# A change to a kernel

A Trainium2 kernel in raw Bass. Each change is traced through the code before it is run; then its result is given, and at the end why.

## The inputs

From the reference program:

~~~python
kernel_name = 'mk_xattn_ffn_d2_seqx_r4_c2a5bc'
~~~

The reference program's inputs, by name, type and shape:

~~~text
x: float32 [2, 1024, 256]
ctx_768: float32 [2, 77, 192]
mask_BxS2_bk0: bool [2, 77]
L0_xattn_ln_x_g: float32 [192]
L0_xattn_ln_x_b: float32 [192]
L0_xattn_ln_l_g: float32 [256]
L0_xattn_ln_l_b: float32 [256]
L0_xattn_qn_g: float32 [64]
L0_xattn_kn_g: float32 [64]
L0_xattn_Wq: float32 [256, 256]
L0_xattn_Wkv: float32 [512, 192]
L0_xattn_Wlkv: float32 [512, 256]
L0_xattn_Wo: float32 [256, 256]
L0_xattn_bo: float32 [256]
L0_ffn_W1: float32 [1024, 256]
L0_ffn_b1: float32 [1024]
L0_ffn_W2: float32 [256, 1024]
L0_ffn_b2: float32 [256]
L0_ffn_scale: float32 []
L1_xattn_Wq: float32 [256, 512]
L1_xattn_Wk: float32 [192, 512]
L1_xattn_Wv: float32 [192, 512]
L1_xattn_Wo: float32 [512, 256]
L1_xattn_bo: float32 [256]
L1_ffn_router_w: float32 [8, 256]
L1_ffn_w1: float32 [8, 256, 1024]
L1_ffn_b1: float32 [8, 1024]
L1_ffn_w2: float32 [8, 1024, 256]
L1_ffn_b2: float32 [8, 256]
~~~

## The kernel

This version passes the check below. Parts that the changes do not touch are left out, as marked.

~~~python
from contextlib import ExitStack
import concourse.bass as bass
from concourse import mybir
F32 = mybir.dt.float32
F32R = mybir.dt.float32r
BF16 = mybir.dt.bfloat16
I32 = mybir.dt.int32
U32 = mybir.dt.uint32
U8 = mybir.dt.uint8
ALU = mybir.AluOpType
ACT = mybir.ActivationFunctionType
AX = mybir.AxisListType
B, S, D, DC, SC = 2, 1024, 256, 192, 77
NT = B * S // 128
# ... lines 15 to 18 left out
NE = 8
CAP = 257
NEG = -1.0e30
# ... lines 22 to 28 stand in the diff
SIDE_RATE = (1.0, 1.4, 1.4, 1.0, 1.0, 1.0, 1.0, 1.0)
def f(ap):
    return ap.bitcast(F32)
def merge(main, *sides):
    owed = [0.0] * len(sides)
    for _ in main:
        for i, (side, per) in enumerate(sides):
            owed[i] += per
            while owed[i] >= 1.0:
                owed[i] -= 1.0
                next(side, None)
def both(*streams):
    for s_ in streams:
        yield from s_
def spaced(*streams):
    for s_ in streams:
        yield from s_
        yield
def drain(*streams):
    for s_ in both(*streams):
        pass
def steps(stream, n):
    for _ in range(n):
        next(stream, None)
def idle(n):
    for _ in range(n):
# ... lines 55 to 65 stand in the diff
            return root.enter_context(nc.semaphore(name))
        ps = root.enter_context(nc.psum_tensor("ps", [128, 8, 512], F32))
        bank = [ps[:, i, :] for i in range(8)]
# ... lines 69 to 142 left out
        HALVES = [(wqk, wqk_in, slice(0, 256)), (wv, wv_in, slice(0, 256)), (wqk, wqk_in, slice(256, 512)), (wo, wo_in, slice(0, 256))]
# ... lines 144 to 165 left out
        xf = s3("xf", [128, 2, 512])
        yr = s3("yr", [128, 4, D])
# ... lines 168 to 176 left out
        yr2 = s3("yr2", [128, 4, D])
        xf2 = s3("xf2", [128, 2, 512])
# ... lines 179 to 181 left out
        sC = Arena(sc_at)
        sc = sC("sc", [128, NT, NE])
        ss = sC("ss", [128, 2, NT])
        tri = sC("tri", [128, 2, 128], BF16)
        same = sC("same", [128, 128], BF16)
        ones = sC("ones", [128, 128])
        io = sC("io", [128, 128], I32)
        cj = sC("cj", [128, 10], I32)
# ... lines 190 to 196 stand in the diff
        sW = Arena(wr_at)
        wr = [sW(f"wr{j}", [128, 2048]) for j in range(2)]
        scb = sc[:, :, :].rearrange("p (b t) e -> p b t e", b=B)
        s4 = Arena(R0.at)
        mk = s4("mk", [128, 2, 128])
        mkb = s4("mkb", [128, 3, NT, NE], BF16)
# ... lines 203 to 205 left out
        pos = s4("pos", [128, NT, NE])
# ... lines 207 to 209 left out
        oh = [s4(f"oh{b}", [128, 8, 128], BF16) for b in range(B)]
        bv = [s4(f"bv{i}", [128, NT, 3, 5], BF16) for i in range(2)]
        idx = s4("idx", [128, NE, 5], U32)
        gate = s4("gate", [128, NE, 5])
# ... lines 214 to 217 left out
        he = [s4(f"he{i}", [128, 8, 516], F32R) for i in range(2)]
        het = [s4(f"het{i}", [128, 516]) for i in range(2)]
        ye = [s4(f"ye{i}", [128, 5, D]) for i in range(2)]
# ... lines 221 to 231 stand in the diff
        d_ln = sem("d_ln")
        d_wqk = sem("d_wqk")
        d_wv = sem("d_wv")
# ... lines 235 to 240 left out
        d_lrow = [sem(f"d_lrow{b}") for b in range(B)]
# ... lines 242 to 244 left out
        d_yd = sem("d_yd")
# ... lines 246 to 268 left out
        g_vals = sem("g_vals")
# ... lines 270 to 292 left out
        p_rT = sem("p_rT")
        p_rl = sem("p_rl")
        p_repT = sem("p_repT")
        p_sel = sem("p_sel")
        p_ix = sem("p_ix")
# ... lines 298 to 329 left out
        v_rnd = sem("v_rnd")
# ... lines 331 to 334 left out
        v_sc = sem("v_sc")
        v_rep = sem("v_rep")
        v_sel = sem("v_sel")
# ... lines 338 to 343 stand in the diff
        v_wh = sem("v_wh")
        v_ye = sem("v_ye")
# ... lines 346 to 364 left out
        a_xf = sem("a_xf")
# ... lines 366 to 374 left out
        def tensor_program(pe):
            busy = [None] * 8
# ... lines 377 to 379 left out
            def clear(b):
                if busy[b]:
                    pe.wait_ge(*busy[b])
                    busy[b] = None
# ... lines 384 to 646 left out
            def values_out(banks):
                for b in range(B):
# ... lines 649 to 662 left out
                    for j, c0 in enumerate((0, 2, 4)):
# ... lines 664 to 667 left out
                        for c in range(c0, min(c0 + 2, 5)):
                            M = 128 if c < 4 else 104
# ... lines 670 to 682 left out
            def scores(n):
# ... lines 684 to 691 left out
                for u in range(2):
                    w_ = slice(308 * u, 308 * u + 308)
# ... lines 694 to 697 left out
            def product(n):
                b, T, m = n // 8, PT1[n % 2], 1 + n % 2
                K = [128, 128, 128, 128, 104]
                clear(m)
                pe.wait_ge(v_pT, n + 1)
                if n == 0:
                    pe.wait_ge(v_vw, 6)
                three(bank[m][:, 0:256], [((T[0][0:K[c], c, :], T[1][0:K[c], c, :]),
                                           (VW[0][0:K[c], b, c, :], VW[1][0:K[c], b, c, :])) for c in range(5)]).then_inc(p_pv, 1)
                busy[m] = (v_x1, n + 1)
            def attention1(g):
                if g == 0:
                    scores(0)
                    warm(7, 12)
                    scores(1)
                    warm(7, 7)
                    yield
                    yield
                for t in range(4):
                    n = 4 * g + t
                    if n + 2 < NT:
                        scores(n + 2)
                    yield
                    clear(6)
                    clear(7)
                    pe.wait_ge(g_pb, n + 1)
                    o = ps[:, 6:8, :].rearrange("p u n -> p (u n)")
                    for c in range(5):
                        op = pe.transpose(o[:, 128 * c:128 * c + 128], Pb[n % 3][:, 128 * c:128 * c + 128], ident[:, :])
                    op.then_inc(p_pT, 1)
                    busy[6] = busy[7] = (v_pT, n + 1)
                    yield
                    if n:
                        product(n - 1)
                        yield
                    yield
                if g == 3:
                    product(NT - 1)
            def route_norm(r):
                yield from idle(3)
            def route_pick(r, turn, lb, rb):
                t0, n = ROUTE[r]
                pe.wait_ge(a_z, 4 + r + 1)
# ... lines 741 to 758 stand in the diff
                if r == 0:
                    pe.wait_ge(d_rt, 48)
                pe.wait_ge(a_xf, turns(r))
                for t in range(n):
                    for k in range(2):
                        op = pe.matmul(bank[lb][:, 8 * t:8 * t + 8], turned(r, k, t), rw[:, k, :], start=k == 0, stop=k == 1)
                op.then_inc(p_rl, 1)
                busy[lb] = (v_lg, r + 1)
                yield
                yield
                if r >= 2:
                    clear(rb)
                    pe.wait_ge(v_rep, r + 1)
                    for i in range(n):
                        op = pe.transpose(bank[rb][:, 128 * i:128 * i + 128],
                                          rep[:, (t0 + i) % 8, :, :, :].rearrange("p r b e -> p (r b e)"), ident[:, :])
                    op.then_inc(p_repT, 1)
                    busy[rb] = (a_scT, r - 1)
                yield
# ... lines 778 to 833 left out
            sd = both(sd, queries(0, q_))
# ... lines 835 to 838 left out
            merge(attention1(0), (sd, 0.6))
            drain(sd)
            for g in range(1, 3):
                qs = queries(g + 1, q_)
# ... lines 843 to 851 stand in the diff
                    warm(1, 12)
                pe.wait_ge(v_sel, n + 1)
# ... lines 854 to 859 left out
            def prefix(m, src):
# ... lines 861 to 879 left out
            for m in (4, 5, 6):
                busy[m] = (v_sel, 11 + 4)
            def index(ex, lead=7, apart=3):
                yield from idle(lead)
                for b in range(B):
                    if b:
                        yield from idle(apart)
                    if b == 0:
                        clear(2)
                    pe.wait_ge(v_oh, 2 * ex + b + 1)
                    for t in range(8):
                        op = pe.matmul(bank[2][:, 15 * b:15 * b + 15], oh[b][:, t, :],
                                       bv[ex % 2][:, 8 * b + t, :, :].rearrange("p s v -> p (s v)"), start=t == 0, stop=t == 7)
                    op.then_inc(p_ix, 1)
                    yield
                busy[2] = (v_gate, ex + 1)
                yield
            def gathered(ex):
                g = gt[ex % 2]
                n = 0
                for c, ss_ in ((0, (0, 1, 4)), (1, (2, 3))):
                    for k in range(2):
                        m = 2 + k
                        clear(m)
# ... lines 904 to 912 left out
            def rows_out(ex, k0, banks):
                for b_, ss_ in banks:
                    clear(b_)
                    for i, s in enumerate(ss_):
                        c0, M = COLS[s]
                        for dc in range(2):
                            op = pe.transpose(bank[b_][0:M, 256 * i + 128 * dc:256 * i + 128 * dc + 128], yT[:, dc, c0:c0 + M],
                                              ident[:, :])
                    op.then_inc(p_yT, 1)
# ... lines 922 to 928 stand in the diff
                gT = GT[ex % 2]
                bk, cs = 4 + 2 * (m % 2) + c, slice(258 * c, 258 * c + 258)
                clear(bk)
                w_ = [slice(1024 * k + 128 * m, 1024 * k + 128 * m + 128) for k in range(2)]
                op = three(bank[bk][:, 0:258], [((wh1[0][:, w_[k]], wh1[1][:, w_[k]]), (gT[0][:, k, cs], gT[1][:, k, cs]))
                                                for k in range(2)])
                busy[bk] = (a_g, 32 + 8 * ex + m + 1)
# ... lines 936 to 995 left out
        def vector_program(v):
            made = {"st": 0}
            def step(op):
                op.then_inc(v_st, 1)
                made["st"] += 1
            def settle():
                v.wait_ge(v_st, made["st"])
            def norm(k, src, n0, n, P=128, twice=False):
# ... lines 1004 to 1015 left out
                v.tensor_scalar(rs[0:P, n0:n0 + n], mv[0:P, n0:n0 + n, 1], scale, eps, ALU.mult, ALU.add).then_inc(v_var, 1)
# ... lines 1017 to 1037 left out
            def split(g):
                for k in range(2):
# ... lines 1040 to 1045 left out
                    v.tensor_tensor(lo, tsp[k][:, :], f(hi), ALU.subtract).then_inc(v_xt, 1)
                    yield
            def ctx(b):
# ... lines 1049 to 1055 left out
                v.tensor_tensor(zc, zc, gc[:, 1, :], ALU.add).then_inc(v_cz, 1)
# ... lines 1057 to 1070 left out
            def proj(b, p, with_v):
# ... lines 1072 to 1078 left out
                def normed(gi):
                    v.wait_ge(g_rq, 4 * P + 2 * gi + 2)
                    if gi == 0 and P:
                        v.wait_ge(p_ht, 8 * P)
                    v.tensor_tensor(qkn[:, 4 * gi:4 * gi + 4, :, :, :].rearrange("p t h a d -> p (t h) a d"),
                                    qkr[gi][:, :, :].rearrange("p t (h d) -> p (t h) d", d=DH).unsqueeze(2).to_broadcast([128, 16, 2, DH]),
                                    ssq[:, 2, gi, :].unsqueeze(2).unsqueeze(3).to_broadcast([128, 16, 2, DH]),
                                    ALU.mult).then_inc(v_qkn, 1)
# ... lines 1087 to 1098 left out
            def head(b, h, pick):
                H, n = 4 * b + h, 0
                for gi in range(2):
# ... lines 1102 to 1105 left out
                    v.tensor_tensor(QB[0:64, h, c], bank[m][0:64, :], f(QA[0:64, h, c]), ALU.subtract).then_inc(v_qb, 1)
# ... lines 1107 to 1176 left out
            def lnf_centre(g):
# ... lines 1178 to 1187 left out
                if g % 2 == 0:
# ... lines 1189 to 1192 left out
                    v.tensor_tensor(yl, yb[0][0:17, 0, :], f(yh), ALU.subtract).then_inc(v_lr, 1)
# ... lines 1194 to 1202 left out
            def lower(call, k, half_, m):
                hi, lo = (xt[j][:, k, 512 * half_:512 * half_ + 512] for j in range(2))
                v.wait_ge(a_xt, 2 * (call - 4) + k + 1)
                v.tensor_tensor(lo, bank[m], f(hi), ALU.subtract).then_inc(v_xt, 1)
            def w1_lora(b, pick):
                for n in range(4):
# ... lines 1209 to 1218 left out
                    v.scalar_tensor_tensor(tsp[1 - n % 2][:, :], bank[pick(n)], scl[:, 0:1], w1[:, k, 512 * a:512 * a + 512],
                                           ALU.mult, ALU.add).then_inc(v_we, 1)
# ... lines 1221 to 1245 left out
            def ffn1(g):
                H = hT[g % 2]
                for m in range(8):
# ... lines 1249 to 1253 left out
                    if m % 2 == 0:
                        v.wait_ge(a_hT, rounded(False, g, m))
                        v.tensor_tensor(H[1][:, m, :], htmp[m % 3][:, :], f(H[0][:, m, :]), ALU.subtract).then_inc(v_hT, 1)
                    yield
            def ffn2(g, banks):
                for t in range(4):
# ... lines 1260 to 1264 left out
                    v.tensor_tensor(xs, bank[banks[t % 2]][:, 0:256], xs, ALU.add).then_inc(v_y, 1)
# ... lines 1266 to 1268 left out
            def keys_values(pick):
# ... lines 1270 to 1277 left out
                for n in range(8):
# ... lines 1279 to 1281 left out
                    v.tensor_tensor(WK[1][:, b, k, c], bank[pick(n)][:, 0:308], f(WK[0][:, b, k, c]), ALU.subtract).then_inc(v_wk, 1)
                    yield
            def values_out(banks):
# ... lines 1285 to 1287 left out
                for b in range(B):
# ... lines 1289 to 1294 left out
                    for j, c0 in enumerate((0, 2, 4)):
                        n, M = min(c0 + 2, 5) - c0, 128 if c0 < 4 else 104
                        v.wait_ge(a_vw, 3 * b + j + 1)
                        v.tensor_tensor(VW[1][0:M, b, c0:c0 + n, :],
                                        bank[banks[(1 + j) % 2]][0:M, 0:256 * n].rearrange("p (c n) -> p c n", c=n),
                                        f(VW[0][0:M, b, c0:c0 + n, :]), ALU.subtract).then_inc(v_vw, 1)
                        yield
            def moments(n0, n):
# ... lines 1303 to 1308 left out
                v.tensor_scalar(rs[:, n0:n0 + n], mv[:, n0:n0 + n, 1], 1.0, 1e-5, ALU.mult, ALU.add).then_inc(v_var, 1)
# ... lines 1310 to 1316 left out
            def scores(n):
# ... lines 1318 to 1324 left out
                v.tensor_tensor(Pb[n % 3][:, 0:616].rearrange("p (u h s) -> p u h s", u=2, h=4), pin,
                                sv.unsqueeze(3).to_broadcast([128, 2, 4, SC]), ALU.subtract).then_inc(v_sub, 1)
            def normed(n):
                v.wait_ge(a_exp, 144 + n + 1)
                step(v.tensor_reduce(sm[:, n % 3, 1, :], Pb[n % 3][:, 0:616].rearrange("p (h s) -> p h s", h=H1), AX.X, ALU.add))
                settle()
                v.reciprocal(sm[:, n % 3, 2, :], sm[:, n % 3, 1, :]).then_inc(v_rec, 1)
            def product(n):
                v.wait_ge(p_pv, 144 + n + 1)
                if n % 4 == 0:
                    v.wait_ge(a_z, n // 4 + 1)
                v.tensor_tensor(x[:, n, :], bank[1 + n % 2][:, 0:256], x[:, n, :], ALU.add).then_inc(v_x1, 1)
                v.wait_ge(v_x1, n + 1)
                step(v.bn_stats(stats[:, n, :], x[:, n, :]))
            def attention1(g):
                if g == 0:
                    scores(0)
                    scores(1)
                    yield
                    normed(0)
                    normed(1)
                    yield
                src = ps[:, 6:8, :].rearrange("p u n -> p (u n)")[:, 0:640].rearrange("p (c n) -> p c n", c=5)
                for t in range(4):
                    n = 4 * g + t
                    if n + 2 < NT:
                        scores(n + 2)
                    yield
# ... lines 1353 to 1364 stand in the diff
                t0, n = ROUTE[r]
# ... lines 1366 to 1384 stand in the diff
                wide = ss[:, 0, ts].unsqueeze(2).to_broadcast([128, n, NE])
                v.wait_ge(p_rl, r + 1)
                step(v.tensor_reduce(ss[:, 0, ts], lv, AX.X, ALU.max))
                settle()
                v.tensor_tensor(ls, lv, wide, ALU.subtract).then_inc(v_lg, 1)
                yield
                v.wait_ge(a_el, r + 1)
                step(v.tensor_reduce(ss[:, 1, ts], ls, AX.X, ALU.add))
                settle()
                step(v.reciprocal(ss[:, 0, ts], ss[:, 1, ts]))
                settle()
                v.tensor_tensor(s4_, ls, wide, ALU.mult).then_inc(v_sc, 1)
                v.wait_ge(v_sc, r + 1)
                v.tensor_copy(rep[:, t0 % 8:t0 % 8 + n, :, t0 // 8, :],
                              s4_.unsqueeze(2).to_broadcast([128, n, 8, NE])).then_inc(v_rep, 1)
                yield
# ... lines 1401 to 1469 left out
            sd, ns_ = both(sd, queries(0, q_)), both(idle(2), norm_n(2))
# ... lines 1471 to 1473 left out
            sd, cs_ = queries(1, q_), constants()
            merge(attention1(0), (sd, 0.6), (cs_, 0.5))
# ... lines 1476 to 1487 stand in the diff
            step(v.tensor_copy(dj[:, 9:10], cj[:, 9:10]))
            settle()
# ... lines 1490 to 1494 left out
            for n in range(10):
# ... lines 1496 to 1502 left out
                v.scalar_tensor_tensor(C_, bank[6][:, 0:1].bitcast(I32), 27 - 3 * n, Q_, ALU.logical_shift_left,
                                       ALU.bitwise_xor).then_inc(v_rnd, 1)
                v.wait_ge(v_rnd, n + 1)
# ... lines 1506 to 1523 left out
            v.tensor_tensor(mkb[:, 2], mkb[:, 2], mkb[:, 0], ALU.add).then_inc(v_sel, 1)
# ... lines 1525 to 1527 left out
            v.tensor_scalar(posf, posf, 1.0, None, ALU.subtract).then_inc(v_sel, 1)
# ... lines 1529 to 1532 left out
            v.tensor_tensor(blk[:, :, :, 1], past[:, :, :], blk[:, :, :, 2], ALU.subtract)
            v.tensor_scalar(blk[:, :, :, 0], past[:, :, :], -1.0, 1.0, ALU.mult, ALU.add)
            step(v.scalar_tensor_tensor(place[:, :, :], past[:, :, :], -128.0, pos[:, :, :], ALU.mult, ALU.add))
            settle()
            for b in range(B):
                ts = slice(8 * b, 8 * b + 8)
                op = v.scalar_tensor_tensor(place[:, ts, :], blk[:, ts, :, 2], b - 128.0, place[:, ts, :], ALU.mult, ALU.add)
# ... lines 1540 to 1546 stand in the diff
                v.tensor_tensor(bv[ex % 2][:, :, :, :], vals[:, :, ex, 0:5].unsqueeze(2).to_broadcast([128, NT, 3, 5]),
                                blk[:, :, ex, :].unsqueeze(3).to_broadcast([128, NT, 3, 5]), ALU.mult)
                for b in range(B):
                    ts = slice(8 * b, 8 * b + 8)
                    if ex:
                        v.wait_ge(p_ix, 2 * (ex - 1) + b + 1)
                    v.tensor_tensor(oh[b][:, :, :], slots[:, :].unsqueeze(1).to_broadcast([128, 8, 128]),
# ... lines 1554 to 1564 stand in the diff
                yield
            def gathered(ex):
                gT = GT[ex % 2]
                for n in range(4):
                    c, k = divmod(n, 2)
                    w_ = 258 if c == 0 else 256
                    cs = slice(258 * c, 258 * c + w_)
                    v.wait_ge(a_gT, 4 * ex + n + 1)
                    v.tensor_tensor(gT[1][:, k, cs], bank[2 + k][:, 0:w_], f(gT[0][:, k, cs]), ALU.subtract).then_inc(v_gT, 1)
                    yield
            def rows_out(ex, banks):
                if ex >= 2 and banks[0][0] == 6:
                    v.wait_ge(d_scat, 80 * (ex - 1))
                v.wait_ge(v_gate, ex + 1)
                for n, (b_, ss_) in enumerate(banks):
                    v.wait_ge(p_yT, 3 * ex + {6: 1, 7: 2, 0: 3}[b_])
                    for i, s in enumerate(ss_):
                        M = COLS[s][1]
# ... lines 1583 to 1588 left out
            for ex in range(NE):
                side_ = both(gathered(ex + 1) if ex + 1 < NE else idle(0), index(ex + 2) if ex + 2 < NE else idle(0))
                for m in range(8):
# ... lines 1592 to 1599 left out
                    v.tensor_tensor(he[1][:, m, :], het[m % 2][:, :], f(he[0][:, m, :]), ALU.subtract).then_inc(v_he, 1)
                    next(second, None)
                for n_ in range(4):
                    next(side_, None)
                    next(side_, None)
                    if n_ == 0 and ex + 1 < NE:
                        v.wait_ge(a_wh, 2 + 6 * ex + 1)
                        v.tensor_tensor(wh1[1][:, 0:1024], wr[0][:, 0:1024], f(wh1[0][:, 0:1024]), ALU.subtract).then_inc(v_wh, 1)
# ... lines 1608 to 1612 left out
                if ex + 1 < NE:
                    w2n, c = wh2[(ex + 1) % 2], slice(1024, 2048)
                    v.wait_ge(a_wh, 2 + 6 * ex + 6)
                    v.tensor_tensor(w2n[1][:, c], wr[1][:, c], f(w2n[0][:, c]), ALU.subtract).then_inc(v_wh, 1)
            rows_out(NE - 1, ((0, (2, 3)),))
        def scalar_program(a):
# ... lines 1619 to 1621 left out
            def copy(dst, src, scale=1.0):
                return a.activation(dst, src, ACT.Copy, scale=scale)
# ... lines 1624 to 1633 left out
            def ctx(b, m):
# ... lines 1635 to 1638 left out
                copy(ctxT[0:64, 1, 0:SC], bank[m][0:64, 128:128 + SC]).then_inc(a_cT, 1)
# ... lines 1640 to 1644 left out
                copy(VA[b][0:SC, 8, :, 0:64], bank[m][0:SC, 256:512].rearrange("p (h d) -> p h d", h=H0)).then_inc(a_vc, 1)
                yield
                yield
            def proj(b, p, pick, with_v):
                P, n = 2 * b + p, 0
                for gi in range(2):
                    for t in range(4):
# ... lines 1652 to 1661 left out
                        if with_v:
# ... lines 1663 to 1666 left out
                            copy(VA[b][:, i, :, 0:64], bank[m][:, 0:256].rearrange("p (h d) -> p h d", h=H0)).then_inc(a_v, 1)
                        yield
                    yield
            def values(pick):
                for i in range(8):
                    a.wait_ge(p_v, i + 1)
                    copy(VA[0][:, i, :, 0:64], bank[pick(i)][:, 0:256].rearrange("p (h d) -> p h d", h=H0)).then_inc(a_v, 1)
                    yield
            def head(b, h, pick):
                H, n = 4 * b + h, 0
                for gi in range(2):
# ... lines 1678 to 1683 left out
                    copy(QA[:, h, c], bank[m]).then_inc(a_qa, 1)
# ... lines 1685 to 1691 left out
                    copy(KB[0:64, h, c], bank[m][0:64, :], gg[0:64, 2:3]).then_inc(a_kb, 1)
# ... lines 1693 to 1696 left out
            def outputs(b, tiles, pick):
                for qt in tiles:
# ... lines 1699 to 1702 left out
                    copy(OT[0][n % 2][:, :], bank[pick(0)][:, 0:256]).then_inc(a_oh, 1)
# ... lines 1704 to 1717 left out
            def upper(call, k, half_, m):
                a.wait_ge(p_xt, 2 * call + k + 1)
                copy(xt[0][:, k, 512 * half_:512 * half_ + 512], bank[m]).then_inc(a_xt, 1)
# ... lines 1721 to 1729 left out
            def w1_lora(b):
                for n in range(4):
# ... lines 1732 to 1735 left out
                    copy(w1e[0][:, k, c], tsp[1 - n % 2][:, :]).then_inc(a_we, 1)
                    yield
            def w2_lora(b, gaps=(1, 0, 1, 0)):
                for k in range(2):
                    for r in (1, 3):
# ... lines 1741 to 1745 left out
                        copy(w2e[0][:, kt - 2:kt + 1:2, :], tsp[r // 2][:, :].rearrange("p (r n) -> p r n", r=2)).then_inc(a_w2e, 1)
                        yield
            def ffn1(g, banks):
                H = hT[g % 2]
                for m in range(8):
# ... lines 1751 to 1759 left out
                    if m not in ROUND_V[g]:
                        a.wait_ge(a_g, 8 * g + m + 1)
                        copy(H[0][:, m, :], htmp[m % 3][:, :]).then_inc(a_hT, 1)
                    yield
            def keys_values(pick):
                yield from idle(6)
                a.wait_ge(g_hT, 16)
                for n in range(8):
                    b, k, c = n // 4, n // 2 % 2, slice(308 * (n % 2), 308 * (n % 2) + 308)
                    a.wait_ge(p_wk, n + 1)
                    copy(WK[0][:, b, k, c], bank[pick(n)][:, 0:308]).then_inc(a_wk, 1)
# ... lines 1771 to 1802 left out
            def attention1(g):
                if g == 0:
                    exps(0)
                    exps(1)
                    yield
                    yield
                src = ps[:, 6:8, :].rearrange("p u n -> p (u n)")[:, 0:640].rearrange("p (c n) -> p c n", c=5)
                for t in range(4):
                    n = 4 * g + t
                    yield
                    a.wait_ge(p_pT, n + 1)
                    if n >= 2:
                        a.wait_ge(p_pv, 144 + n - 1)
                    copy(PT1[n % 2][0][:, :, :], src).then_inc(a_pT, 1)
                    if n + 2 < NT:
                        exps(n + 2)
                    yield
                    if n:
                        yield
                    yield
            def route_norm(r):
# ... lines 1824 to 1852 stand in the diff
                ls = lg[:, t0:t0 + n, :]
                a.wait_ge(v_lg, r + 1)
                a.activation(ls, ls, ACT.Exp).then_inc(a_el, 1)
                yield
                if r >= 2:
                    c = 128 * (t0 - 8)
                    a.wait_ge(p_repT, r - 1)
                    copy(scT[:, c:c + 128 * n], bank[rb][:, 0:128 * n]).then_inc(a_scT, 1)
                yield
            two = lambda n: n % 2
            def upper_weights(i):
                w_, w_in, c = HALVES[i]
                copy(w_[0][:, :, c], w_in[:, :, c]).then_inc(a_whi, 1)
# ... lines 1866 to 1910 left out
            sd, vw_ = both(sd, queries(0, q_)), values_out((1, 2))
# ... lines 1912 to 1914 left out
            merge(attention1(0), (sd, 0.6), (ns_, 0.8))
            drain(sd, ns_)
            for g in range(1, 3):
                qs = queries(g + 1, q_)
                ns_ = norm_n(3) if g == 1 else idle(0)
# ... lines 1920 to 1928 stand in the diff
                    w_ = 258 if c == 0 else 256
                    a.wait_ge(p_gT, 4 * ex + n + 1)
                    if ex >= 2 and n == 0:
                        a.wait_ge(p_h, 32 + 8 * (ex - 2) + 8)
                    copy(GT[ex % 2][0][:, k, 258 * c:258 * c + w_], bank[2 + k][:, 0:w_]).then_inc(a_gT, 1)
                    yield
            a.wait_ge(d_yd, 80)
            a.wait_ge(v_rep, 5)
            for j, w_ in enumerate((wh1, wh2[0])):
                a.wait_ge(d_we[j], 16)
                copy(w_[0][:, :], wr[j][:, :]).then_inc(a_wh, 1)
            drain(gathered(0))
            for ex in range(NE):
                side_ = gathered(ex + 1) if ex + 1 < NE else idle(0)
                for m in range(8):
# ... lines 1944 to 1952 left out
                    if m % 4 != 3:
# ... lines 1954 to 1956 left out
                        copy(he[0][:, m, :], het[m % 2][:, :]).then_inc(a_he, 1)
                for s in range(4):
                    next(side_, None)
                    next(side_, None)
                    if ex + 1 < NE and s < 3:
# ... lines 1962 to 1969 left out
                        for i in range(2):
                            if s == 0:
                                c = slice(1024 * i, 1024 * i + 1024)
                                copy(wh1[0][:, c], wr[0][:, c]).then_inc(a_wh, 1)
                            else:
                                c = slice(1024 * (s - 1) + 512 * i, 1024 * (s - 1) + 512 * i + 512)
                                copy(w2n[:, c], wr[1][:, c]).then_inc(a_wh, 1)
# ... lines 1977 to 1985 left out
        def gpsimd_program(g_):
            made = {"st": 0}
            def step(op):
                op.then_inc(g_st, 1)
                made["st"] += 1
            def settle():
                g_.wait_ge(g_st, made["st"])
# ... lines 1993 to 1995 left out
            def add_bias(g):
                g_.wait_ge(v_z, g + 1)
                g_.tensor_tensor(x[:, 4 * g:4 * g + 4, :], x[:, 4 * g:4 * g + 4, :],
                                 row0[:, :].unsqueeze(1).to_broadcast([128, 4, D]), ALU.add).then_inc(g_bo, 1)
            def add_row(g):
                g_.tensor_tensor(x[:, 4 * g:4 * g + 4, :], x[:, 4 * g:4 * g + 4, :],
                                 row2[:, :].unsqueeze(1).to_broadcast([128, 4, D]), ALU.add).then_inc(g_row, 1)
# ... lines 2003 to 2022 left out
            def w1_lora(b):
                for n in range(4):
                    k, c = n // 2, slice(512 * (n % 2), 512 * (n % 2) + 512)
                    g_.wait_ge(a_we, 4 * b + n + 1)
                    g_.tensor_tensor(w1e[1][:, k, c], tsp[1 - n % 2][:, :], f(w1e[0][:, k, c]), ALU.subtract).then_inc(g_w1e, 1)
            def w2_lora(b):
                for k in range(2):
                    yield
                    for r in (1, 3):
                        w_ = slice(2 * r + k - 2, 2 * r + k + 1, 2)
                        g_.wait_ge(a_w2e, 4 * b + 2 * k + r // 2 + 1)
                        g_.tensor_tensor(w2e[1][:, w_, :], tsp[r // 2][:, :].rearrange("p (r n) -> p r n", r=2), f(w2e[0][:, w_, :]),
                                         ALU.subtract).then_inc(g_w2e, 1)
                        yield
            def ffn1(g):
                H = hT[g % 2]
                for m in range(8):
                    if m % 2:
# ... lines 2041 to 2044 left out
                        g_.tensor_tensor(H[1][:, m, :], htmp[m % 3][:, :], f(H[0][:, m, :]), ALU.subtract).then_inc(g_hT, 1)
# ... lines 2046 to 2053 left out
            def normed(n):
                pbh = Pb[n % 3][:, 0:616].rearrange("p (h s) -> p h s", h=H1)
                g_.wait_ge(v_rec, n + 1)
                g_.tensor_tensor(pbh, pbh, sm[:, n % 3, 2, :].unsqueeze(2).to_broadcast([128, H1, SC]), ALU.mult).then_inc(g_pb, 1)
            def attention1(g):
                if g == 0:
                    yield
                    normed(0)
                    normed(1)
                    yield
                for t in range(4):
                    n = 4 * g + t
                    yield
                    yield
                    if n:
                        yield
                    if n + 2 < NT:
                        normed(n + 2)
                    yield
            def constants():
# ... lines 2074 to 2092 left out
                step(g_.iota(io[:, :], [[128, NT], [0, NE]], base=0, channel_multiplier=0))
                settle()
                step(g_.tensor_copy(vals[:, :, :, 0].rearrange("p t e -> p (t e)"), io[:, :]))
                settle()
                step(g_.iota(io[:, :], [[0, 128]], base=0, channel_multiplier=1))
                settle()
                step(g_.tensor_copy(vals[:, :, :, 1].rearrange("p t e -> p (t e)"), io[:, :]))
# ... lines 2100 to 2125 stand in the diff
            g_.memset(one[:, SC:128], 0.0).then_inc(g_one, 1)
            g_.wait_ge(g_one, 1)
            g_.memset(one[:, 0:SC], 1.0).then_inc(g_one, 1)
# ... lines 2129 to 2140 left out
            def lower_weights(i):
                w_, w_in, c = HALVES[i]
                g_.wait_ge(a_whi, i + 1)
                g_.tensor_tensor(w_[1][:, :, c], w_in[:, :, c], f(w_[0][:, :, c]), ALU.subtract).then_inc(g_wlo, 1)
# ... lines 2145 to 2211 left out
                step(g_.memset(pb[:, 616:640], 0.0))
            drain(norm_n(3))
            cs_ = constants()
# ... lines 2215 to 2226 stand in the diff
                op = g_.memset(f(gT[:, :, 514:516]), 0.0)
            for g in gt:
                op = g_.memset(g[:, 4, :], 0.0)
            op.then_inc(g_gz, 1)
            for j, w_ in enumerate((wh1, wh2[0])):
                for i in range(4):
                    c = slice(512 * i, 512 * i + 512)
                    g_.wait_ge(v_rnd, 4 * j + i + 1)
                    if i == 0:
# ... lines 2236 to 2241 stand in the diff
            g_.wait_ge(d_out, 80)
            def scatter(ex, k):
                s_ = LEAVE[k]
                M = COLS[s_][1]
# ... lines 2246 to 2248 left out
                g_.indirect_dma_start(out, bass.IndirectOffsetOnAxis(ap=idx[0:M, ex, s_:s_ + 1], axis=0),
                                      ye[ex % 2][0:M, s_, :], None, compute_op=ALU.add).then_inc(d_scat, 16)
            for ex in range(NE):
                if ex + 1 < NE:
                    c = slice(1024, 2048)
                    g_.wait_ge(a_wh, 2 + 6 * ex + 2)
                    g_.tensor_tensor(wh1[1][:, c], wr[0][:, c], f(wh1[0][:, c]), ALU.subtract).then_inc(g_wh, 1)
# ... lines 2256 to 2258 left out
                if ex + 1 < NE:
                    w2n = wh2[(ex + 1) % 2]
                    for i in range(2):
                        c = slice(512 * i, 512 * i + 512)
                        g_.wait_ge(a_wh, 2 + 6 * ex + 2 + i + 1)
                        g_.tensor_tensor(w2n[1][:, c], wr[1][:, c], f(w2n[0][:, c]), ALU.subtract).then_inc(g_wh, 1)
# ... lines 2265 to 2272 left out
        def sync_program(sp):
# ... lines 2274 to 2350 left out
            for j in range(2):
                fetch_w(0, j)
# ... lines 2353 to 2359 stand in the diff
            for j in range(2):
                sp.wait_ge(a_wh, j + 1)
# ... lines 2362 to 2383 left out
    I = {k: np.asarray(v) for k, v in inputs.items()}
# ... lines 2385 to 2426 left out
~~~

## The check

Each version is built for the chip and then run in the instruction-level simulator with its race detector on. The run must end, and the outputs must be finite and agree with the reference within bounds. A version can fail by a data race, a semaphore race, a deadlock, NaN or inf, wrong values, a read of memory that it has not written, or a refusal by the build. The simulator fills memory that was never written with NaN and refuses most reads of bytes that still belong to an earlier tile.

## Change 1, to the kernel above

~~~diff
--- before.py
+++ after.py
@@ -22,7 +22,7 @@
 SIZE = {F32: 4, F32R: 4, I32: 4, U32: 4, BF16: 2, U8: 1}
 HEADS = [(b, h) for b in range(B) for h in range(H0)]
 COLS = [(0, 128), (128, 128), (258, 128), (386, 128), (256, 2)]
-ROUTE = [(0, 4), (4, 4), (8, 4), (12, 2), (14, 2)]
+ROUTE = [(0, 4), (4, 4), (8, 3), (11, 3), (14, 2)]
 LEAVE = (0, 1, 4, 2, 3)
 MAX_AT = (4, 6, 7, 9, 10, 12, 13, 15)
 ROUND_V = ((1, 5), (1, 5), (1, 5), (1, 5))
@@ -55,11 +55,10 @@
         yield
 def rounded(on_v, g, m):
     return sum((m_ in ROUND_V[g_]) == on_v for g_ in range(g + 1) for m_ in range(8 if g_ < g else m + 1))
-def last_routes(p2, n4, p3, p4):
-    drain(n4)
-    for stream in (p2, p2, p3, p4, p3, p3, p4, p4, p2, p3, p3, p4, p4):
+def some(stream, n):
+    for _ in range(n):
         next(stream, None)
-    drain(p2, p3, p4)
+        yield
 def build(nc, A, out, y_dram):
     with ExitStack() as root:
         def sem(name):
@@ -190,7 +189,7 @@
         dj = sC("dj", [128, 13], I32)
         slots = sC("slots", [128, 128], BF16)
         vals = sC("vals", [128, NT, NE, 6], BF16)
-        gres = sC("gres", [128, 2, 4, NE])
+        gres = sC("gres", [128, 2, 8, NE])
         rep = sC("rep", [128, 8, 8, B, NE])
         scT = sC("scT", [128, 1024])
         assert sC.at <= wr_at
@@ -221,11 +220,11 @@
         yT = s4("yT", [128, 2, 516])
         assert s4.at <= sc_at
         def normed_tile(r, i):
-            return yr[:, i, :] if r < 3 else yr2[:, 2 * (r - 3) + i, :]
+            return yr2[:, i, :] if r == 3 else yr[:, i, :]
         def turned(r, k, i):
-            return xf[:, k, 128 * i:128 * i + 128] if r < 3 else xf2[:, k, 256 * (r - 3) + 128 * i:256 * (r - 3) + 128 * i + 128]
+            return (xf2 if r == 3 else xf)[:, k, 128 * i:128 * i + 128]
         def turns(r):
-            return 2 * r + 2 if r < 3 else r + 4
+            return 2 * r + 2 if r < 4 else 9
         yd = y_dram.rearrange("(t p) d -> p t d", p=128)
         od = out.rearrange("(t p) d -> p t d", p=128)
         d_x = [sem(f"d_x{g}") for g in range(4)]
@@ -338,6 +337,7 @@
         v_cnd = sem("v_cnd")
         v_oh = sem("v_oh")
         v_idx = sem("v_idx")
+        v_ix0 = sem("v_ix0")
         v_gate = sem("v_gate")
         v_gT = sem("v_gT")
         v_he = sem("v_he")
@@ -741,18 +741,18 @@
                 pe.wait_ge(v_z, 8 + r + 1)
                 for k in range(2):
                     m = turn[k % len(turn)]
-                    c0 = 0 if r < 3 else 256 * k
-                    if r < 3 or k == 0:
+                    c0 = 0 if r < 4 else 256 * k
+                    if r < 4 or k == 0:
                         clear(m)
                     for t in range(n):
                         op = pe.transpose(bank[m][:, c0 + 128 * t:c0 + 128 * t + 128],
                                           normed_tile(r, t)[:, 128 * k:128 * k + 128], ident[:, :])
-                    if r < 3 or k:
+                    if r < 4 or k:
                         op.then_inc(p_rT, 1)
-                        busy[m] = (a_xf, turns(r) - 1 + k if r < 3 else turns(r))
-                    if r < 3:
-                        yield
-                if r >= 3:
+                        busy[m] = (a_xf, turns(r) - 1 + k if r < 4 else turns(r))
+                    if r < 4:
+                        yield
+                if r == 4:
                     yield
                     yield
                 clear(lb)
@@ -843,9 +843,15 @@
                 rs_ = both(idle(6 if g == 1 else 3), route_norm(g - 1), idle(3 if g == 1 else 6), route_pick(g - 1, (0,), 0, 0))
                 merge(attention1(g), (qs, 0.6), (rs_, 1.0))
                 drain(qs, rs_)
-            rs_ = both(idle(3), route_norm(2), idle(8), route_pick(2, (0, 3), 0, 3))
-            merge(attention1(3), (rs_, 1.0), (both(idle(12), route_norm(3)), 1.0))
-            last_routes(rs_, route_norm(4), route_pick(3, (4,), 7, 4), route_pick(4, (5,), 6, 5))
+            p2, p3, p4 = route_pick(2, (0, 3), 0, 3), route_pick(3, (4, 5), 7, 4), route_pick(4, (1,), 6, 5)
+            merge(attention1(3), (both(idle(6), some(p2, 2)), 1.0))
+            steps(p3, 2)
+            steps(p2, 1)
+            steps(p3, 1)
+            steps(p4, 2)
+            steps(p2, 2)
+            steps(p4, 1)
+            drain(p3, p4, p2)
             clear(6)
             for n in range(10):
                 if n >= 6:
@@ -922,7 +928,7 @@
                     k0 += len(ss_)
                     busy[b_] = (v_ye, 5 * ex + k0)
             warm(1, 30)
-            pe.wait_ge(g_vals, 5)
+            pe.wait_ge(g_vals, 3)
             drain(index(0))
             warm(1, 46)
             def first_layer(ex, m, c):
@@ -1353,12 +1359,21 @@
                     v.wait_ge(a_pT, n + 1)
                     v.tensor_tensor(PT1[n % 2][1][:, :, :], src, f(PT1[n % 2][0][:, :, :]), ALU.subtract).then_inc(v_pT, 1)
                     yield
+                    if n == NT - 3:
+                        normed(n + 2)
+                        yield
+                        yield
+                        continue
+                    if n == NT - 2:
+                        product(n - 2)
+                        yield
                     if n:
                         product(n - 1)
                         yield
                     if n + 2 < NT:
                         normed(n + 2)
-                    yield
+                    if n != NT - 2:
+                        yield
                 if g == 3:
                     product(NT - 1)
             def route_norm(r):
@@ -1366,19 +1381,20 @@
                 moments(t0, n)
                 yield
                 v.wait_ge(g_rstd, NORM["r", r])
-                if 0 < r < 3:
-                    v.wait_ge(p_rT, 2 * r)
-                    v.wait_ge(d_yd, 16 * r)
+                if r in (1, 2, 4):
+                    v.wait_ge(p_rT, 2 * min(r, 3))
+                    v.wait_ge(d_yd, 16 * min(r, 3))
                 for i in range(1, n, 2):
                     op = centred(normed_tile(r, i), x[:, t0 + i, :], t0 + i)
-                    if i == n - 1:
+                    if i + 2 >= n:
                         op.then_inc(v_z, 1)
                     yield
-                if n == 2:
+                if n < 4:
                     yield
             def route_pick(r, lb):
                 t0, n = ROUTE[r]
-                yield from idle(3)
+                if r < 2:
+                    yield from idle(3)
                 ts = slice(t0, t0 + n)
                 lv = bank[lb][:, 0:8 * n].rearrange("p (t e) -> p t e", t=n)
                 ls, s4_ = lg[:, ts, :], sc[:, ts, :]
@@ -1476,12 +1492,15 @@
             drain(sd, cs_)
             for g in range(1, 3):
                 qs = queries(g + 1, q_)
-                rs_ = both(idle(6 if g == 1 else 3), route_norm(g - 1), idle(3 if g == 1 else 6), route_pick(g - 1, 0))
+                rs_ = both(idle(6 if g == 1 else 2), route_norm(g - 1), idle(3 if g == 1 else 7), route_pick(g - 1, 0))
                 merge(attention1(g), (qs, 0.6), (rs_, 1.0))
                 drain(qs, rs_)
-            rs_ = both(idle(3), route_norm(2), idle(8), route_pick(2, 0))
-            merge(attention1(3), (rs_, 1.0), (both(idle(12), route_norm(3)), 1.0))
-            last_routes(rs_, route_norm(4), route_pick(3, 7), route_pick(4, 6))
+            p2, p3, p4 = route_pick(2, 0), route_pick(3, 7), route_pick(4, 6)
+            merge(attention1(3), (both(idle(1), route_norm(2)), 1.0), (both(idle(12), route_norm(3)), 1.0))
+            drain(route_norm(4))
+            steps(p2, 1)
+            steps(p3, 1)
+            drain(p2, p3, p4)
             C_, Q_ = (cnd[:, i:i + 1] for i in range(2))
             v.wait_ge(v_con, 2)
             v.tensor_tensor(dj[:, 0:9], cj[:, 0:9], cj[:, 1:10], ALU.bitwise_xor)
@@ -1540,7 +1559,7 @@
             step(op)
             settle()
             v.wait_ge(g_con, 8)
-            v.wait_ge(g_vals, 5)
+            v.wait_ge(g_vals, 3)
             def index(ex, after=7):
                 if ex >= 2:
                     v.wait_ge(p_ix, 2 * (ex - 2) + 2)
@@ -1554,11 +1573,18 @@
                                     place[:, ts, ex].unsqueeze(2).to_broadcast([128, 8, 128]), ALU.is_equal).then_inc(v_oh, 1)
                     yield
                 yield from idle(after)
-                v.wait_ge(p_ix, 2 * ex + 2)
                 w_ = bank[2][:, 0:30].rearrange("p (b s v) -> p b s v", b=B, s=3)
                 to_i, to_g = (a_[:, ex, 0:4].rearrange("p (b s) -> p b s", b=B) for a_ in (idx, gate))
+                if ex == 0:
+                    v.wait_ge(p_ix, 1)
+                    with nc.allow_low_precision(reason="small integers"):
+                        v.tensor_reduce(to_i[:, 0], w_[:, 0, 0:2, 0:2], AX.X, ALU.add).then_inc(v_ix0, 1)
+                v.wait_ge(p_ix, 2 * ex + 2)
                 with nc.allow_low_precision(reason="small integers"):
-                    v.tensor_reduce(to_i, w_[:, :, 0:2, 0:2], AX.X, ALU.add)
+                    if ex:
+                        v.tensor_reduce(to_i, w_[:, :, 0:2, 0:2], AX.X, ALU.add)
+                    else:
+                        v.tensor_reduce(to_i[:, 1], w_[:, 1, 0:2, 0:2], AX.X, ALU.add)
                     v.tensor_reduce(idx[0:2, ex, 4:5], w_[0:2, :, 2, 0:2], AX.XY, ALU.add).then_inc(v_idx, 1)
                 v.tensor_reduce(to_g, w_[:, :, 0:2, 2:5], AX.X, ALU.add)
                 v.tensor_reduce(gate[0:2, ex, 4:5], w_[0:2, :, 2, 2:5], AX.XY, ALU.add).then_inc(v_gate, 1)
@@ -1824,29 +1850,29 @@
                 t0, n = ROUTE[r]
                 yield
                 a.wait_ge(g_nmr, 4 + r + 1)
-                if 0 < r < 3:
-                    a.wait_ge(p_rT, 2 * r)
-                    a.wait_ge(d_yd, 16 * r)
+                if r in (1, 2, 4):
+                    a.wait_ge(p_rT, 2 * min(r, 3))
+                    a.wait_ge(d_yd, 16 * min(r, 3))
                 for i in range(0, n, 2):
                     op = normal(normed_tile(r, i), t0 + i)
-                    if i == n - 2:
+                    if i + 2 >= n:
                         op.then_inc(a_z, 1)
                     yield
                 if n == 2:
                     yield
             def route_pick(r, turn, rb):
                 t0, n = ROUTE[r]
-                if r < 3:
+                if r < 4:
                     for k in range(2):
                         a.wait_ge(p_rT, 2 * r + k + 1)
-                        if r and k == 0:
+                        if 0 < r < 3 and k == 0:
                             a.wait_ge(p_rl, r)
-                        copy(xf[:, k, :], bank[turn[k % len(turn)]]).then_inc(a_xf, 1)
+                        copy((xf2 if r == 3 else xf)[:, k, 0:128 * n], bank[turn[k % len(turn)]][:, 0:128 * n]).then_inc(a_xf, 1)
                         yield
                 else:
                     a.wait_ge(p_rT, turns(r))
-                    copy(xf2[:, :, 256 * (r - 3):256 * (r - 3) + 256],
-                         bank[turn[0]].rearrange("p (k n) -> p k n", k=2)).then_inc(a_xf, 1)
+                    a.wait_ge(p_rl, 3)
+                    copy(xf[:, :, 0:256], bank[turn[0]].rearrange("p (k n) -> p k n", k=2)).then_inc(a_xf, 1)
                     yield
                     yield
                 yield
@@ -1920,9 +1946,16 @@
                 rs_ = both(idle(8 if g == 1 else 5), route_norm(g - 1), idle(1 if g == 1 else 4), route_pick(g - 1, (0,), 0))
                 merge(attention1(g), (qs, 0.6), (ns_, 0.8), (rs_, 1.0))
                 drain(qs, ns_, rs_)
-            rs_ = both(idle(5), route_norm(2), idle(6), route_pick(2, (0, 3), 3))
-            merge(attention1(3), (rs_, 1.0), (both(idle(12), route_norm(3)), 1.0))
-            last_routes(rs_, route_norm(4), route_pick(3, (4,), 4), route_pick(4, (5,), 5))
+            p2, p3, p4 = route_pick(2, (0, 3), 3), route_pick(3, (4, 5), 4), route_pick(4, (1,), 5)
+            merge(attention1(3), (both(idle(1), route_norm(2), idle(5), some(p2, 2)), 1.0), (both(idle(13), route_norm(3)), 1.0))
+            steps(p3, 2)
+            drain(route_norm(4))
+            steps(p2, 2)
+            steps(p4, 1)
+            steps(p3, 2)
+            steps(p2, 1)
+            steps(p4, 3)
+            drain(p3, p4, p2)
             def gathered(ex):
                 for n in range(4):
                     c, k = divmod(n, 2)
@@ -2100,26 +2133,32 @@
             def route_norm(r):
                 both_factors(("r", r), *ROUTE[r])
                 yield from idle(3)
-            def route_pick(r):
-                t0, n = ROUTE[r]
-                yield from idle(4)
+            def thirds(t0, n):
                 ts = slice(t0, t0 + n)
                 s4_, g0, g1 = sc[:, ts, :], gres[:, 0, 0:n], gres[:, 1, 0:n]
+                step(g_.tensor_copy(vals[:, ts, :, 2], s4_))
+                settle()
+                step(g_.tensor_tensor(g0, s4_, vals[:, ts, :, 2], ALU.subtract))
+                settle()
+                step(g_.tensor_copy(vals[:, ts, :, 3], g0))
+                settle()
+                step(g_.tensor_tensor(g1, g0, vals[:, ts, :, 3], ALU.subtract))
+                settle()
+                g_.tensor_copy(vals[:, ts, :, 4], g1).then_inc(g_vals, 1)
+            def route_pick(r):
+                yield from idle(4)
                 g_.wait_ge(v_sc, r + 1)
-                step(g_.tensor_copy(vals[:, ts, :, 2], s4_))
-                settle()
-                step(g_.tensor_tensor(g0, s4_, vals[:, ts, :, 2], ALU.subtract))
-                settle()
-                step(g_.tensor_copy(vals[:, ts, :, 3], g0))
-                settle()
-                step(g_.tensor_tensor(g1, g0, vals[:, ts, :, 3], ALU.subtract))
-                settle()
-                g_.tensor_copy(vals[:, ts, :, 4], g1).then_inc(g_vals, 1)
+                thirds(*ROUTE[r])
                 yield
             def gather(ex):
-                g_.wait_ge(v_idx, ex + 1)
+                if ex:
+                    g_.wait_ge(v_idx, ex + 1)
+                else:
+                    g_.wait_ge(v_ix0, 1)
                 for c, ss_ in ((0, (0, 1, 4)), (1, (2, 3))):
                     for s in ss_:
+                        if ex == 0 and s == 4:
+                            g_.wait_ge(v_idx, 1)
                         M = COLS[s][1]
                         g_.indirect_dma_start(gt[ex % 2][0:M, s, :], None, y_dram,
                                               bass.IndirectOffsetOnAxis(ap=idx[0:M, ex, s:s + 1], axis=0)).then_inc(d_gat[ex % 2][c], 16)
@@ -2215,12 +2254,11 @@
             merge(attention1(0), (cs_, 0.5))
             drain(cs_)
             for g in range(1, 3):
-                rs_ = both(idle(6 if g == 1 else 3), route_norm(g - 1), idle(3 if g == 1 else 6), route_pick(g - 1))
+                rs_ = both(idle(6 if g == 1 else 2), route_norm(g - 1), idle(3 if g == 1 else 7), route_pick(g - 1))
                 merge(attention1(g), (rs_, 1.0))
                 drain(rs_)
-            rs_ = both(idle(3), route_norm(2), idle(8), route_pick(2))
-            merge(attention1(3), (rs_, 1.0), (both(idle(12), route_norm(3)), 1.0))
-            last_routes(rs_, route_norm(4), route_pick(3), route_pick(4))
+            merge(attention1(3), (both(idle(1), route_norm(2)), 1.0), (both(idle(12), route_norm(3)), 1.0))
+            drain(route_norm(4))
             g_.wait_ge(d_yd, 80)
             g_.wait_ge(p_rl, 5)
             for gT in (*GT[0], *GT[1]):
@@ -2236,6 +2274,9 @@
                         g_.wait_ge(a_wh, j + 1)
                     op = g_.tensor_tensor(w_[1][:, c], wr[j][:, c], f(w_[0][:, c]), ALU.subtract)
                 op.then_inc(g_wh, 1)
+            g_.wait_ge(v_sc, 5)
+            g_.wait_ge(v_rnd, 9)
+            thirds(8, 8)
             g_.wait_ge(g_gz, 1)
             gather(0)
             gather(1)
@@ -2353,7 +2394,9 @@
             for r, (t0, n) in enumerate(ROUTE):
                 sp.wait_ge(a_z, 4 + r + 1)
                 sp.wait_ge(v_z, 8 + r + 1)
-                src = yr[:, :, :] if r < 3 else yr2[:, 2 * (r - 3):2 * (r - 3) + 2, :]
+                if r == 3:
+                    sp.wait_ge(d_yd, 48)
+                src = (yr2 if r == 3 else yr)[:, 0:n, :]
                 sp.dma_start(yd[:, t0:t0 + n, :], src).then_inc(d_yd, 16)
                 sp.dma_start(od[:, t0:t0 + n, :], x[:, t0:t0 + n, :]).then_inc(d_out, 16)
             sp.wait_ge(p_rl, 5)
~~~

### Trace

1. Hunks in order.
- `ROUTE`: r=2 becomes tiles 8-10, r=3 tiles 11-13.
- `last_routes` is replaced by `some`.
- `gres` grows to 8 tiles.
- `normed_tile`, `turned`, `turns`: r=3 uses `yr2`/`xf2`, r=4 uses `yr`/`xf`; turns = 2, 4, 6, 8, 9.
- New semaphore `v_ix0`.
- PE `route_pick`: the form with one `p_rT` increment per half for r<4.
- PE tail: r=3 turns in banks 4, 5, r=4 in bank 1; new step order.
- PE `g_vals` wait goes from 5 to 3.
- Vector `attention1`: `product(12)` is deferred.
- Vector `route_norm` and `route_pick`: new waits and idles.
- Vector tail order; `g_vals` 3.
- Vector `index(0)`: early reduce of bank 2 after `p_ix >= 1`.
- Scalar `route_norm`, `route_pick` and tail.
- GpSimd `thirds`, `gather(0)` waits, tail, `thirds(8, 8)`.
- Sync: `d_yd >= 48` before r=3, new source slice.

2. Counts. `p_rT` and `a_xf` rise by 2 for r=0..3 (to 8) and by 1 for r=4 (9), which matches `turns`. For r=3, `busy[4]=(a_xf,7)` and `busy[5]=(a_xf,8)`; for r=4, `busy[1]=(a_xf,9)`. With n=3, Scalar runs i=0,2 and increments `a_z` at i=2 only; Vector runs i=1 and increments `v_z` once. `g_vals` is 2 from r=0,1 plus 1 from `thirds(8, 8)`, giving 3. The constants agree.

3. PE tail order by hand. p2 turns k=0 (bank 0, `p_rT` 5) and k=1 (bank 3, 6) inside `attention1(3)`. Then p3 turns (7, 8). The p2 logits follow (`p_rl` 3). p3 logits after `a_xf >= 8` give `p_rl` 4. `steps(p4, 2)` transposes into bank 1 (9). `steps(p2, 2)` passes one yield, then does the rep transposes into bank 3 (`p_repT` 1). p4 logits give `p_rl` 5. The drain gives p3 rep (bank 4, `p_repT` 2) and p4 rep (bank 5, 3). Increments come in r order, as the waits `r + 1` and `r - 1` need. `clear(1)` waits on `busy[1]=(v_x1,15)` from `product(14)`, and banks 6, 7 are cleared by `(v_pT,16)`.

4. Scalar tail. p2 copies (5, 6), p3 copies (7, 8), then `route_norm(4)`. `steps(p2, 2)` passes the bare yield and issues exp r=2. p4 copies after `p_rT >= 9` and `p_rl >= 3` (`a_xf` 9). Then exp r=3 (`a_el` 4), the p2 `scT` copy, exp r=4 (`a_el` 5), then p3's `scT` copy and p4's. Is `xf` overwritten while r=2 logits read it? `a.wait_ge(p_rl, 3)` closes that. Is `yr` overwritten by r=4 too early? `p_rT >= 6` covers the r=2 transposes and `d_yd >= 48` the r=2 store.

5. Cycles in the tail? Vector issues lg2, lg3, then finishes p2, p3, p4. PE rep2 needs `v_rep` 3, which needs `a_el` 3, issued on Scalar before its wait on `p_rT` 9. Scalar's `scT` copy of r=2 needs `p_repT` 1, which PE issues after the p4 transposes; those need `a_z` 9 and `v_z` 13, both issued earlier. Vector lg4 needs `p_rl` 5, which needs only `a_xf` 9 and rep2. No cycle appears.

6. Early `route_norm(2)` and `route_norm(3)` on Vector. In g=3, t=0 the main yields are: 1 after `scores`, 2 after the `v_pT` op, 3 after `product(11)`, 4 after `normed(14)`. `idle(1)` spends yield 1, so `moments(8, 3)` comes at yield 2; tiles 8-10 were produced in g=2 (`product(10)` at n=11). n=13 now has yields 5-8 with no product. n=14 has yields 9, 10, then `product(12)` with 11 and `product(13)` with 12. `idle(12)` puts `moments(11, 3)` at yield 13, after `product(13)`. The total stays 16 yields. PE `product(14)` clears bank 1 on `v_x1` 13, which Vector issues after `a_pT` 15; PE's transposes for n=14 precede it, so this resolves. The bodies of `moments` and `both_factors` are left out.

7. `d_yd` sharing. The r=3 store is now issued only after `d_yd >= 48`, so the value 48 can come only from the first three stores. The values 16 and 32 are fenced because `a_z` for r=1, 2 follows those waits. 80 is the full count. The new Sync wait closes the semaphore question.

8. `thirds(8, 8)`. It reads `sc[:, 8:16]` after `v_sc >= 5` and uses `gres[:, 0, 0:8]`, which fits the new shape. Growth is 2·4·8·4 = 256 bytes; `wr_at` is left out, so the total cannot be formed. Vector waits `g_vals >= 3` after its ten `v_rnd` rounds, so `v_rnd >= 9` can be met. `gres` reuse after the r=1 call is separated by the `settle` wait that stands before the `g0` write in `thirds`. `vals` is read by `bv` only after `g_vals` 3.

9. The split reduce in `index(0)`. PE writes, for b=0, `bank[2][:, 0:15]` with eight matmuls and increments `p_ix` to 1. After `idle(apart)` it waits `pe.wait_ge(v_oh, 2 * ex + b + 1)`, which is 2, and writes `bank[2][:, 15:30]` on all 128 partitions, incrementing to 2. `clear(2)` runs only `if b == 0`. Under `drain(index(0))` the idles emit no instructions.

Vector issues `oh[0]` (`v_oh` 1), `oh[1]` (`v_oh` 2), then the new lines `v.wait_ge(p_ix, 1)` and `v.tensor_reduce(to_i[:, 0], w_[:, 0, 0:2, 0:2], ...)`. This reads bank 2, columns 0,1,5,6, on 128 partitions.

What orders this read against the b=1 matmuls? They start once `v_oh >= 2`, which Vector raised before the reduce, and once the b=0 group is through. The reduce starts once `p_ix >= 1`, which is the end of that same b=0 group. `v_ix0` is waited on only by GpSimd `gather`; PE never waits on it. The old single wait `p_ix >= 2 * ex + 2` now comes after the early reduce. So both are released by the same event, and neither waits for the other.

The bytes are disjoint: columns 0-14 against 15-29. The Trainium skill, "PSUM — Partial Sum Buffer", states that two engines on the same bank and quadrant at once collide, also at disjoint columns, and that PSUM must be guarded by bank and quadrant rather than by address. Both accesses cover all four quadrants of bank 2. The b=1 `start=True` clears bits only, so b=0 data stays; the fault is the unordered access itself. The printed lines of both `index` functions are complete around this point and contain no ordering edge.

10. `gather(0)`. s=0,1 read `idx[:, 0, 0:2]` after `v_ix0` 1. s=4 waits `v_idx >= 1`, raised by the reduce issued after the `to_i[:, 1]` reduce on Vector's in-order queue; s=2,3 are issued after that wait. The same pairing of an unmarked reduce and a marked one existed before, and the skill page above calls the VectorE queue strict FIFO. This is a lesser risk than step 9.

11. Weighing. Counts, tail orders and `d_yd` close. The bank 2 read in step 9 is unordered against the TensorE write on every schedule. A space assert on `gres` is possible but unshown. The forecast is a data race: a PSUM bank conflict between Vector's early reduce and the b=1 matmuls of `index(0)`.

Verdict before the run: it fails with a data race (chance of passing: 14 in 100).

### Result

The version failed with a data race.

~~~text
PsumBankConflict: PSUM bank conflict (core 0): PE WRITE(ps) and the earlier DVE READ(ps) both use PSUM bank 2, partitions 0-31, and nothing orders them: the earlier instruction is DVE instruction #815 and engine PE is only synchronized with DVE instructions through #814.
Prior Instruction I-8549 : DVE TensorReduce wait:S[p_ix]>=1 out=[dt.uint32@idx_184_set:[[40, 128], [1, 2]]] in=[dt.float32@ps_set+1024:[[4096, 128], [5, 2], [1, 2]]] op=AluOpType.add axis=AxisListType.X  update:S[v_ix0]++1
Current Instruction I-4711 :  PE Matmult wait:S[v_oh]>=2 out=[dt.float32@ps_set+1039:[[4096, 128], [1, 15]]] in=[dt.bfloat16@bv0_182_set+120:[[240, 128], [1, 15]], dt.bfloat16@oh1_181_set:[[1024, 128], [1, 128]]] start_tensor_calc=True stop_tensor_calc=False tile_size=(128, 128) tile_position=(0, 0) 
~~~

## Trying a fix

Step 9 found this fault. DVE #815, I-8549, is the early `to_i[:, 0]` reduce; PE's I-4711, writing at `ps_set+1039`, opens the b=1 group. PE's `v_oh` wait reaches only #814. Index 0's second group must wait for `v_ix0`, which keeps the early reduce and gather.

~~~diff
--- before.py
+++ after.py
@@ -893,4 +893,6 @@
                     if b == 0:
                         clear(2)
+                    if ex == 0 and b:
+                        pe.wait_ge(v_ix0, 1)
                     pe.wait_ge(v_oh, 2 * ex + b + 1)
                     for t in range(8):
~~~

All b=1 matmuls of index 0 now start after the reduce completes, so bank 2 has an order. The reduce needs only `p_ix` 1, from the b=0 group, and both one-hot writes precede it in Vector's order, so no cycle appears. `v_ix0` rises once and no count or space changes. The later reduces still wait for `p_ix` 2, and PE's next use of bank 2, in `gathered(0)`, for `v_gate`. A hidden fault after this point is the remaining risk. Chance of passing: 88 in 100.

The patched version passed the check.

The pass confirms that `pe.wait_ge(v_ix0, 1)` orders bank 2 without a deadlock and that no fault was hidden behind it in the simulator; the patched version was not run on a chip. The patch cures the fault and keeps the early gather. It gives up the overlap of the early reduce with the b=1 matmuls. Raising Vector's early `p_ix` wait to 2 would also give an order, but the reduce and the first gathers would then wait for both groups.

## Why change 1 failed

The rule comes from the Trainium skill, "PSUM — Partial Sum Buffer": two engines on one bank and quadrant at once collide, even at disjoint columns. Before the change, `v.wait_ge(p_ix, 2 * ex + 2)` held every read until both groups had finished.

On a chip. The failing version would be harmed when the two overlap: the same page reports status 1004 and wrong read data, here gather indices (not run).

The trace in hindsight. Step 9 decided it and holds: it found the unordered pair before the run.

Step 6 rested on the left-out `moments` and `both_factors`, step 8 on the left-out `wr_at`. The run started, so the `gres` space doubt is settled. The patched version keeps the tail orders, the `d_yd` waits and `gather(0)` of steps 3-7 and 10, so the simulator accepts them; on a chip, not run.

To carry over. When a read of a PSUM result is split so that part of it waits on an earlier semaphore value, check whether another engine still accesses the same bank and quadrant, at any columns, after that value. Disjoint columns do not separate the two; another bank, another quadrant or a wait does.
